# A change to a kernel

A Trainium2 kernel in raw Bass. Each change is traced through the code before it is run; then its result is given, and at the end why.

## The inputs

From the reference program:

~~~python
kernel_name = 'mk_adaln_d1_jaxref_r4_58890e'
_drawn_inputs = setup_inputs
def setup_inputs(seed: int=0):
    np.random.seed(seed)
    _w = jnp.asarray
    def _L0_attn_setup():
        import jax, jax.numpy as jnp
        import numpy as np
        B, T, EMB, HEADS = (4, 512, 256, 16)
        CHUNK = EMB // HEADS
        key = jax.random.key(seed)
        kx, kq, kk, kv, ku = jax.random.split(key, 5)
        s = CHUNK ** (-0.5)
        return {'x': jax.random.normal(kx, (B, T, EMB), jnp.float32), 'Wq': jax.random.normal(kq, (CHUNK, CHUNK), jnp.float32) * s, 'Wk': jax.random.normal(kk, (CHUNK, CHUNK), jnp.float32) * s, 'Wv': jax.random.normal(kv, (CHUNK, CHUNK), jnp.float32) * s, 'Wu': jax.random.normal(ku, (EMB, EMB), jnp.float32) * EMB ** (-0.5), 'bu': jnp.zeros((EMB,), jnp.float32)}
    _L0_attn_in = _L0_attn_setup()
    def _L0_ffn_setup():
        import jax, jax.numpy as jnp
        import numpy as np
        E = 16
        K = 4
        NG = 4
        TG = 2
        SCALE = 2.5
        NORM_TOPK = True
        H = 256
        I = 128
        SH_I = I * 2
        B, S = (2, 512)
        key = jax.random.key(seed)
        ks = jax.random.split(key, 9)
        def w(k, shape, fan_in):
            return jax.random.normal(k, shape, jnp.float32) * (1.0 / np.sqrt(fan_in))
        return {'hidden_states': jax.random.normal(ks[0], (B, S, H), jnp.float32), 'gate_w': w(ks[1], (E, H), H), 'gate_bias': jnp.zeros((E,), jnp.float32), 'Wg': w(ks[2], (E, I, H), H), 'Wu': w(ks[3], (E, I, H), H), 'Wd': w(ks[4], (E, H, I), I), 'Ws_g': w(ks[5], (SH_I, H), H), 'Ws_u': w(ks[6], (SH_I, H), H), 'Ws_d': w(ks[7], (H, SH_I), SH_I)}
    _L0_ffn_in = _L0_ffn_setup()
    _L0_c = _w((lambda *s: np.random.randn(*s).astype(np.float32) * 0.05)(1, 256))
    _L0_wmod = _w((lambda *s: np.random.randn(*s).astype(np.float32) * 0.05)(256, 6 * 256) * 256 ** (-0.5))
    _d = {'L0_attn_x': _L0_attn_in['x'], 'L0_attn_Wq': _L0_attn_in['Wq'], 'L0_attn_Wk': _L0_attn_in['Wk'], 'L0_attn_Wv': _L0_attn_in['Wv'], 'L0_attn_Wu': _L0_attn_in['Wu'], 'L0_attn_bu': _L0_attn_in['bu'], 'L0_ffn_gate_w': _L0_ffn_in['gate_w'], 'L0_ffn_gate_bias': _L0_ffn_in['gate_bias'], 'L0_ffn_Wg': _L0_ffn_in['Wg'], 'L0_ffn_Wu': _L0_ffn_in['Wu'], 'L0_ffn_Wd': _L0_ffn_in['Wd'], 'L0_ffn_Ws_g': _L0_ffn_in['Ws_g'], 'L0_ffn_Ws_u': _L0_ffn_in['Ws_u'], 'L0_ffn_Ws_d': _L0_ffn_in['Ws_d'], 'L0_c': _L0_c, 'L0_wmod': _L0_wmod}
    _x0 = _d['L0_attn_x']
    _d['L0_attn_x'] = jax.random.normal(jax.random.fold_in(jax.random.key(seed), 1), (1, 4096, 256), dtype=_x0.dtype)
    del _x0
    return _d
def setup_inputs(seed=0):
    import zlib
    import numpy as np
    out = dict(_drawn_inputs(seed))
    spreads = {'L0_attn_bu': (0.0, 0.1), 'L0_ffn_gate_bias': (0.0, 0.1)}
    factors = {}
    for name, (base, spread) in spreads.items():
        noise = np.random.default_rng([zlib.crc32(name.encode()), seed]).standard_normal(out[name].shape)
        drawn = base * np.exp(spread * noise) if base else spread * noise
        out[name] = jnp.asarray(drawn.astype(out[name].dtype))
    for name, factor in factors.items():
        out[name] = (out[name] * factor).astype(out[name].dtype)
    return out
~~~

## The kernel

This version passes the check below. Parts that the changes do not touch are left out, as marked.

~~~python
import itertools
from contextlib import ExitStack
import concourse.bass as bass
from concourse import mybir
F32 = mybir.dt.float32
F32R = mybir.dt.float32r
BF16 = mybir.dt.bfloat16
I32 = mybir.dt.int32
ALU = mybir.AluOpType
ACT = mybir.ActivationFunctionType
AX_X = mybir.AxisListType.X
P = 128
T = 4096
D = 256
H = 16
C = D // H
NS = D // P
NT = T // P
BW = 512
NB = T // BW
TPB = BW // P
# ... lines 22 to 25 left out
HG = H // NG4
RG = P // 2
ROWS = 3 * C
SROWS = ROWS + 1
VC = C + 1
E = 16
TOPK = 4
NG = 4
TG = 2
RSCALE = 2.5
I = 128
U = E + 2
WU = 2 * NS * I + D
EPG = E // NG
# ... lines 40 to 53 stand in the diff
        sp.wait_ge(t["s_recips"], 16 * n)
    sp.dma_start(t["lc"][:, :], d["sums"][0, n].rearrange("a (q m) -> (a q) m", m=HG * BW // P)).then_inc(t["s_lc"], 16)
def reciprocals(dve, t, n):
    dve.wait_ge(t["s_lc"], 16 * (n + 1))
    dve.reciprocal(t["lc"][:, :], t["lc"][:, :]).then_inc(t["s_recip"], 1)
def reciprocals_out(sp, t, d, n):
    sp.wait_ge(t["s_recip"], n + 1)
    sp.dma_start(d["sums"][1, n].rearrange("a (q m) -> (a q) m", m=HG * BW // P), t["lc"][:, :]).then_inc(t["s_recips"], 16)
def reciprocals_in(sp, t, d, n):
    sp.wait_ge(t["s_recips"], 16 * (n + 1))
    if n:
        sp.wait_ge(t["s_ym"], n)
    for a in range(HG):
        sp.dma_start(t["lb"][32 * a:32 * (a + 1), :], d["sums"][1, n, a:a + 1, :].broadcast_to([32, BW])
# ... lines 68 to 81 stand in the diff
    if b:
        eng.wait_ge(t["s_xg"], 16 * b)
    eng.dma_start(x_of(t, b), d["x"].rearrange("a (n p) c -> p (a n) c", p=P)[:, n:n + TPB, :]).then_inc(t["s_xg"], 16)
def x_of(t, b):
    return t["x"][:, TPB * (b % XR):TPB * (b % XR) + TPB, :]
def biased(pool, t, b):
    pool.wait_ge(t["s_xg"], 16 * (b + 1))
    pool.tensor_tensor(x_of(t, b), x_of(t, b), t["gab"][:, D:2 * D].unsqueeze(1).broadcast_to([P, TPB, D]),
                       ALU.add).then_inc(t["s_xb"], 1)
# ... lines 91 to 94 left out
def load_k_part(eng, t, d, G, ab, part, c0, c1, which):
    rows = d["ks"][part % 2, HG * C * G:HG * C * (G + 1), c0:c1]
    r0 = RG * ab + C * part
    eng.dma_start(t["K"][G % 2][r0:r0 + C, :, c0:c1].bitcast(F32),
                  rows.rearrange("(p g c) n -> g c p n", g=2, c=C)[ab]).then_inc(which, 16)
def load_q(eng, t, d, n):
    G, j = BLOCKS[n]
    for ab in range(2):
        for part in range(3):
            rows = d["qs"][part // 2, HG * C * G:HG * C * (G + 1), j * BW:(j + 1) * BW]
            r0 = RG * ab + C * part
            eng.dma_start(t["Q"][r0:r0 + C, n % QR, :, :].bitcast(F32),
                          rows.rearrange("(p g c) n -> g c p n", g=2, c=C)[ab]).then_inc(t["s_q"][n % QR], 16)
def stored(eng, t, c):
    eng.wait_ge(t["s_store"][c % 4], 16 * (c // 4 + 1))
def prepare(nc, t, d):
    with ExitStack() as ctx:
        def sb(name, shape, dt):
            return ctx.enter_context(nc.sbuf_tensor(name, shape, dt))
        def sem(name):
            return ctx.enter_context(nc.semaphore(name))
# ... lines 116 to 122 left out
        wrep = sb("wrep", [P, 3, C], F32)
        onb = t["od"][:, 0, 0:P].rearrange("p (h o) -> p h o", o=C)
        swap = t["gab"][:, 0:2 * P].rearrange("p (s n) -> p s n", n=P)
# ... lines 126 to 131 stand in the diff
        ve = sb("ve", [P, NT], F32)
        rstd = sb("rstd", [P, NT], F32)
        half = sb("half", [P, NT], F32)
        grow = t["od"][0:1, 0, :]
        burow = t["od"][0:1, 1, NT * 6:NT * 6 + D]
        gbt, gtmp = x[:, 0:3, :], x[0:1, TPB:TPB + 3, :]
        scolb = t["beyond"][:, 0:NS * P].rearrange("p (s n) -> p s n", n=P)
        t["ones"] = t["lb"][0:1, :]
# ... lines 140 to 144 left out
        modr = ctx.enter_context(nc.psum_tensor("modr", [P, BW], F32))
        s_c, s_wm, s_wr, s_bu = sem("c_in"), sem("wmod_in"), sem("wrep_in"), sem("bu_in")
        s_wm2 = sem("wmod_rest_in")
        s_x = [sem(f"x_in{g}") for g in range(4)]
        s_store = t["s_store"]
        s_pool, s_const, s_dve = sem("pool_chain"), sem("constants"), sem("dve_chain")
        s_silu, s_modp, s_mod = sem("silu_c"), sem("mod_psum"), sem("mod_ready")
        s_grow, s_bc, s_ve, s_rstd, s_xn = sem("ga_row"), sem("ga_bcast"), sem("ve"), sem("rstd"), sem("xn")
        s_ones, s_wide = sem("ones_row"), sem("silu_c_wide")
        s_tp, s_hT, s_wbd = sem("transposed"), sem("hT_ready"), sem("wbd_ready")
        s_qk, s_hi, s_lo = sem("qk_psum"), sem("high_part"), sem("low_part")
        s_vp, s_vc, s_v1 = sem("v_psum"), sem("v_copied"), sem("v_ones")
        GT = NT // 4
        chunks = [(b, 0, w) for b in range(NB) for w in range(2)] + [(0, 1, w) for w in range(2)]
        with nc.Block() as block:
            @block.sync
            def _(sp):
# ... lines 162 to 175 left out
                for c, (b, s, w) in enumerate(chunks):
# ... lines 177 to 180 left out
                    if c == 5:
                        stored(sp, t, 0)
# ... lines 183 to 188 stand in the diff
                def link(ins):
                    n[0] += 1
                    ins.then_inc(s_pool, 1)
                    pool.wait_ge(s_pool, n[0])
                def select(out, op, fill, base, pattern, channels):
                    link(pool.affine_select(out=out, in_=out, compare_op=op, fill=fill, base=base,
# ... lines 195 to 203 left out
                def power(g):
                    pool.wait_ge(s_ve, g + 1)
                    c0, c1 = g * GT, (g + 1) * GT
                    pool.tensor_tensor(rstd[:, c0:c1], ve[:, c0:c1], half[:, c0:c1], ALU.pow).then_inc(s_rstd, 1)
                    pool.wait_ge(s_rstd, g + 1)
# ... lines 209 to 226 left out
            def _(dve):
# ... lines 228 to 235 left out
                for w in range(3):
                    ins = dve.scalar_tensor_tensor(
                        out=wbd[:, w, :].rearrange("p (h o) -> p h o", o=C), in0=onb[:, :, :],
                        scalar=scale if w < 2 else 1.0, in1=wrep[:, w, :].unsqueeze(1).broadcast_to([P, P // C, C]),
                        op0=ALU.mult, op1=ALU.mult)
                ins.then_inc(s_wbd, 1)
                def modulation():
                    dve.wait_ge(s_modp, 1)
                    link(dve.tensor_copy(t["mod"][:, 0:4], modp[:, 0:4]))
# ... lines 245 to 252 stand in the diff
                    yield from floor_gate(gtmp[:, 0, :], gtmp)
                    yield dve.tensor_copy(grow[:, 0:D], gtmp[:, 0, :])
                    dve.wait_ge(s_bu, 16)
                    dve.tensor_tensor(grow[:, D:2 * D], gtmp[:, 0, :], burow[:, :], ALU.mult).then_inc(s_mod, 1)
                def floor_gate(src, b):
                    yield dve.tensor_scalar(b[:, 1, :], src, -1.0, None, ALU.mult)
                    yield dve.tensor_tensor(b[:, 1, :], b[:, 1, :], src, ALU.max)
                    yield dve.tensor_scalar(b[:, 2, :], src, 0.0, 2.0, ALU.is_ge, ALU.mult)
# ... lines 261 to 263 left out
                def statistics(g):
# ... lines 265 to 272 left out
                    dve.tensor_scalar(ve[:, ts[0]:ts[-1] + 1], mv[:, ts[0]:ts[-1] + 1, 1], EPS, None,
                                      ALU.add).then_inc(s_ve, 1)
                def normalised(b):
# ... lines 276 to 278 left out
                    for i in range(TPB * b, TPB * (b + 1)):
                        dve.tensor_scalar(xn[:, b % 2, i % TPB, :], x[:, i, :], mv[:, i, 0:1], rstd[:, i:i + 1],
                                          ALU.subtract, ALU.mult).then_inc(s_xn, 1)
# ... lines 282 to 307 left out
            def _(act):
# ... lines 309 to 315 left out
                act.wait_ge(s_mod, 1)
# ... lines 317 to 330 left out
                for c, (b, s, w) in enumerate(chunks):
# ... lines 332 to 336 left out
                    act.activation(hl[:, c % PR, 0, :], qk[c % QKR][:, :], ACT.Copy).then_inc(s_hi, 1)
# ... lines 338 to 340 left out
            def _(pe):
# ... lines 342 to 369 left out
                def gate_columns():
                    pe.wait_ge(s_wm2, 16)
                    pe.wait_ge(s_mod, 1)
# ... lines 373 to 398 left out
                pe.wait_ge(s_mod, 2)
# ... lines 400 to 415 left out
BLOCKS = [(G, j) for G in range(NG4) for j in (range(NB) if G % 2 == 0 else range(NB - 1, -1, -1))]
STEPS = [(G, j, k) for G, j in BLOCKS for k in key_order(j)]
FIRST = [i for i, step in enumerate(STEPS) if i == 0 or STEPS[i - 1][:2] != step[:2]]
LAST = [i - 1 for i in FIRST[1:]] + [len(STEPS) - 1]
NUMBER = {gj: n for n, gj in enumerate(BLOCKS)}
# ... lines 421 to 424 left out
    c0 = query_start(*STEPS[s][1:])
    return [(max(c0, h), h + BW // 2) for h in (0, BW // 2) if c0 < h + BW // 2]
# ... lines 427 to 433 stand in the diff
def clock(now):
    s = min(int(now), len(STEPS) - 1)
    return BEGINS[s] + (now - s) * (BEGINS[s + 1] - BEGINS[s])
def attention_order():
    jobs = []
    for n, (G, j) in enumerate(BLOCKS):
# ... lines 440 to 450 left out
    events, turned, chain = [], [], []
    ring, sent, asked, weighed = [0], [0], [0], [0]
    def fill(times):
        i = sum({"ST": 2, "X": 1}.get(kind, 0) for kind, e in events)
        events.append(("FILL", (i, times)))
# ... lines 456 to 459 left out
    def scores(now, most=len(jobs)):
        until = sent[0] + most
        while sent[0] < min(until, len(jobs)) and target(now) >= sent[0] + 1 - 1e-6:
            x, first, last = jobs[sent[0]]
# ... lines 464 to 473 left out
    def closing(now):
        before = len(events)
# ... lines 476 to 480 left out
        while chain and chain[0][0] <= clock(now):
            events.append(chain.pop(0)[1])
        return 1 if one else len(jobs)
    def weigh(now, upto_piece):
        while weighed[0] < upto_piece:
            s, h = pieces[weighed[0]]
            events.append(("PV", (s, h)))
            weighed[0] += 1
# ... lines 489 to 495 stand in the diff
    cut_at = cut_at[:3 * U]
# ... lines 497 to 501 left out
    for s, (G, j, k) in enumerate(STEPS):
        if s == K1_AT[0]:
            events.append(("K1", None))
# ... lines 505 to 511 stand in the diff
            events.append(("K", (0, K0_AT.index(s), None)))
        if s == WU_AT:
# ... lines 514 to 532 left out
        for u, at in enumerate(cut_at, NX):
            if s == at - 3:
                events.append(("WL", u))
            if s == at:
# ... lines 537 to 547 stand in the diff
        weigh(s, PIECES_BEFORE[s - 1] + 1 if s >= 1 else 0)
        scores(s + 1, closing(s + 1))
    weigh(len(STEPS), len(pieces))
    closing(len(STEPS) + 99)
    assert sent[0] == len(jobs) and not turned and not chain
    return events
def attend(nc, t, d):
    with ExitStack() as ctx:
        def sb(name, shape, dt):
            return ctx.enter_context(nc.sbuf_tensor(name, shape, dt))
        def sem(name):
            return ctx.enter_context(nc.semaphore("at_" + name))
# ... lines 560 to 566 left out
        od = t["od"]
# ... lines 568 to 570 left out
        S = [ctx.enter_context(nc.psum_tensor(f"S{i}", [P, 2, BW], F32)) for i in range(S_RING)]
        ST = [ctx.enter_context(nc.psum_tensor(f"ST{i}", [P, BW], F32)) for i in range(ST_BANKS)]
        O = ctx.enter_context(nc.psum_tensor("O", [P, BW], F32))
        s_piece = t["s_piece"]
        s_k = [None] + [sem(f"k{G}_in") for G in range(1, NG4)]
        s_q = t["s_q"]
        s_m = [sem(f"m_in{i}") for i in range(2)]
        s_ones, s_zero = t["s_ones"], sem("o_zero")
        s_full, s_free, s_nm = sem("s_full"), sem("s_free"), sem("nm_full")
        s_st, s_exp, s_pv, s_od = sem("st_full"), sem("exp_done"), sem("pv_done"), sem("od_done")
        s_tri = sem("triangle_cleared")
        s_pad, s_pads = sem("pad_made"), sem("pads_out")
        s_wl, s_wp, s_ws = sem("w_in"), sem("w_parts"), sem("w_out")
# ... lines 584 to 586 left out
        for kind, e in events:
# ... lines 588 to 594 left out
            def need(name, which, value):
                if value > reached.get(name, 0):
                    reached[name] = value
                    eng.wait_ge(which, value)
# ... lines 599 to 601 left out
        with nc.Block() as block:
            @block.sync
            def _(sp):
# ... lines 605 to 611 left out
                for kind, e in events:
                    if kind == "K1":
                        need("ones", s_ones[0], 16 * 2)
                        for g in range(2):
                            row = RG * g + ROWS
# ... lines 617 to 623 left out
                    elif kind == "L3":
                        reciprocals_out(sp, t, d, e)
                    elif kind == "L4":
                        reciprocals_in(sp, t, d, e)
                    elif kind == "L5":
                        heads_placed(sp, t, e, *BLOCKS[e])
                    elif kind == "LW":
# ... lines 631 to 636 stand in the diff
                        G, i, _ = e
                        if G > 1:
                            need("st", s_st, turns_upto(LAST[NB * (G - 1) - 1]))
                            need("ws", s_ws, 32 * NX)
                        if G:
                            load_k_part(sp, t, d, G, i // 3, i % 3, 0, T, s_k[G])
# ... lines 643 to 650 left out
                    elif kind == "M":
                        need("free", s_free, ring_of[("MT", e)] + 1)
                        for ab in range(2):
                            row = RG * ab + ROWS
# ... lines 655 to 679 left out
            def _(pool):
                need = needs(pool)
                for kind, e in events:
# ... lines 683 to 686 left out
                    elif kind == "PAD":
                        need("wl", s_wl, 16 * NX)
                        pool.memset(pad[:, 0:D + E], 0.0).then_inc(s_pad, 1)
                        pool.iota(pad[:, D + E:D + E + TPB * NG], [[P, TPB], [0, NG]], base=2 * T,
                                  channel_multiplier=1, allow_small_or_imprecise_dtypes=True).then_inc(s_pad, 1)
                    elif kind == "WP":
# ... lines 693 to 695 left out
                        if gated:
                            pool.tensor_tensor(wraw[:, :], wraw[:, :], t["gbB"][:, :], ALU.mult).then_inc(s_wp, 1)
# ... lines 698 to 701 left out
                    elif kind == "ST" and e[1] == 1:
                        s = e[0]
                        G, j, k = STEPS[s]
                        if k >= TPB * j:
# ... lines 706 to 708 left out
                            pool.affine_select(out=tri, in_=tri, compare_op=ALU.is_ge, fill=0.0, base=0,
                                               pattern=[[0, HG], [1, P]], channel_multiplier=-1).then_inc(s_tri, 1)
            @block.tensor
            def _(pe):
# ... lines 713 to 720 left out
                for kind, e in events:
                    if kind == "S":
                        slot, (n, p, r, c, w), first = e
                        G, j = BLOCKS[n]
# ... lines 725 to 745 left out
                    elif kind == "ST":
                        s, p = e
                        G, j, k = STEPS[s]
# ... lines 749 to 771 left out
                    elif kind == "PV":
                        s, h = e
                        G, j, k = STEPS[s]
# ... lines 775 to 795 left out
            def _(act):
                need = needs(act)
                for kind, e in events:
                    if kind == "ST":
                        s, p = e
                        G, j, k = STEPS[s]
# ... lines 802 to 809 left out
                    elif kind == "X":
                        i = turn_of["X", e]
                        need("st", s_st, i + 1)
                        need("wp", s_wp, 3 * e)
# ... lines 814 to 822 stand in the diff
                dve.memset(O[:, :], 0.0).then_inc(s_zero, 1)
                for kind, e in events:
                    if kind == "S":
                        slot, (n, p, r, c, w), first = e
                        need("full", s_full, slot + 1)
                        if first and n >= 2:
# ... lines 829 to 850 left out
                            dve.tensor_tensor(t["wu"][:, s, :], t["wu"][:, s, :], t["gab"][:, 0:D], ALU.mult
                                              ).then_inc(t["s_wus"], 1)
def project(nc, t, d, whole):
    with ExitStack() as ctx:
        def sb(name, shape, dt):
            return ctx.enter_context(nc.sbuf_tensor(name, shape, dt))
        def sem(name):
            return whole.enter_context(nc.semaphore(name))
        wu, gwT = t["wu"], t["gwT"]
# ... lines 860 to 866 left out
        r = t["routing"]
        pj = [ctx.enter_context(nc.psum_tensor(f"pj{i}", [P, BW], F32)) for i in range(2)]
# ... lines 869 to 875 stand in the diff
        s_route, s_pool = sem("router_chain"), sem("pool_chain2")
        s_gl, s_sig, s_mask, s_place = sem("gl"), sem("sigmoid"), sem("chosen"), sem("place")
        s_rows = sem("rows_ready")
        t["s_sig"], t["s_x1"], t["s_rows"] = s_sig, s_x1, s_rows
        s_xb, s_yT = t["s_xb"], t["s_yT"]
        s_const, s_xm, s_mul = sem("route_constants"), sem("x_normed"), sem("x_scaled")
        xe = t["xe"]
# ... lines 883 to 904 stand in the diff
            act.dma_start(r["bias"], d["gbias"].unsqueeze(0).broadcast_to([P, E])).then_inc(s_bias, 16)
            def sigmoid(g):
                act.wait_ge(s_gl, g + 1)
                act.activation(r["scores"][g], gl[g][:, 0:QT * E].rearrange("p (a n) -> p a n", n=E),
                               ACT.Sigmoid).then_inc(s_sig, 1)
            def normalised(b):
                act.wait_ge(s_rstd, b + 1)
                act.wait_ge(s_pj, 2 * min(b + 2, NB))
                for i in range(TPB):
                    act.activation(xe[:, TPB * b + i, 0:D], x_of(t, b)[:, i, :], ACT.Identity,
                                   scale=rstd[:, b % 2, i:i + 1], bias=down[:, b % 2, i:i + 1]).then_inc(s_xm, 1)
            def normed(b):
                for s in range(NS):
# ... lines 918 to 924 stand in the diff
                if 0 <= k - 2 < NB:
                    normed(k - 2)
                if k in (6, 10):
# ... lines 928 to 934 stand in the diff
                n[0] += 1
                ins.then_inc(s_pool, 1)
# ... lines 937 to 953 left out
            link(pool.affine_select(out=r["upto4"], in_=r["upto4"], compare_op=ALU.is_ge, fill=0.0,
                                    base=0, pattern=[[1, NG], [-1, NG]], channel_multiplier=0))
            pool.memset(r["carry"][:, 0, :], 0.0).then_inc(s_const, 1)
            def power(b):
                pool.wait_ge(s_ve, b + 1)
                pool.tensor_scalar(down[:, b % 2, :], mv[:, b % 2, :, 0], -1.0, None, ALU.mult)
# ... lines 960 to 972 stand in the diff
            n = [0]
# ... lines 974 to 988 left out
            def residual(b):
                dve.wait_ge(s_xb, b + 1)
                for i in range(2):
                    dve.wait_ge(s_pj, 2 * b + i + 1)
                    x = x_of(t, b)[:, 2 * i:2 * i + 2, :]
                    dve.tensor_tensor(x, x, pj[i][:, :].rearrange("p (a n) -> p a n", a=2),
                                      ALU.add).then_inc(s_x1r, 1)
                    route(3)
                dve.wait_ge(s_x1r, 2 * b + 2)
                for i in range(TPB):
                    dve.bn_stats(stats[:, b % 2, i, :], x_of(t, b)[:, i, :]).then_inc(s_dve, 1)
# ... lines 1000 to 1005 left out
                dve.tensor_scalar(ve[:, b % 2, :], mv[:, b % 2, :, 1], EPS, None, ALU.add).then_inc(s_ve, 1)
            def modulated(b):
# ... lines 1008 to 1011 left out
                dve.tensor_tensor(rows, rows, t["modB"][:, 1, :].unsqueeze(1).broadcast_to([P, TPB, D]),
                                  ALU.mult).then_inc(s_mul, 1)
                route(5)
                dve.wait_ge(s_mul, b + 1)
                dve.tensor_tensor(rows, rows, t["modB"][:, 0, :].unsqueeze(1).broadcast_to([P, TPB, D]),
                                  ALU.add).then_inc(s_xn, 1)
                route(5)
            def routed():
                dve.wait_ge(s_sig, 1)
                dve.wait_ge(s_bias, 16)
# ... lines 1022 to 1032 stand in the diff
                if k == 6:
                    routing["left"] = routed()
            route(6 * NT)
            dve.nop().then_inc(s_rows, 1)
        def tensor(pe):
            def proj(b):
                pe.wait_ge(s_yT, 16 * HG * (len(BLOCKS) - NB + b + 1))
# ... lines 1040 to 1069 left out
            for k in range(steps_in):
# ... lines 1071 to 1076 left out
                if k == 7:
                    pe.wait_ge(s_const, 1)
                    pe.wait_ge(s_mask, 1)
                    count_places(pe, t, 0, gl[0][:, QT * E:QT * (E + 2 * NG)]).then_inc(s_place, 1)
    return sync, scalar, gpsimd, vector, tensor
QT = 4 * TPB
# ... lines 1083 to 1157 left out
def place_rows(dve, t, g, counted):
    r = t["routing"]
    place, both, later = r["place"], r["both"], r["later"]
    within, sums = (counted[:, i * QT * NG:(i + 1) * QT * NG].rearrange("p (t e) -> p t e", e=NG) for i in range(2))
# ... lines 1162 to 1184 left out
    over, ntile, upto4, cum, past = (r[k] for k in ("over", "ntile", "upto4", "cum", "past"))
# ... lines 1186 to 1202 left out
    yield dve.scalar_tensor_tensor(out=r["row_f"], in0=r["skip"], scalar=float(BW), in1=r["row_f"],
                                   op0=ALU.mult, op1=ALU.add)
# ... lines 1205 to 1214 left out
def experts(nc, t, d, project_sync, project_scalar, project_gpsimd, project_vector, project_tensor):
# ... lines 1216 to 1219 left out
    for q, (kind, x) in enumerate(jobs):
# ... lines 1221 to 1230 left out
    for q, k, last in items:
# ... lines 1232 to 1240 left out
    with ExitStack() as ctx:
        def sb(name, shape, dt):
            return ctx.enter_context(nc.sbuf_tensor(name, shape, dt))
        def sem(name):
            return ctx.enter_context(nc.semaphore("ex_" + name))
        whi, wlo, xe = t["whi"], t["wlo"], t["xe"]
        xs = sb("xs", [P, TPB, XW], F32)
        xb = xs[:, :, 0:D]
# ... lines 1249 to 1263 left out
        ring = len(yab)
# ... lines 1265 to 1273 left out
        s_xs, s_xb, s_cws = sem("tile_in"), sem("block_in"), sem("cw_out")
        s_cwb = [sem(f"cw_in{k}") for k in range(EPG)]
        s_yab = [sem(f"pair_in{i}") for i in range(6)]
        s_sc, s_out, s_part = sem("rows_out"), sem("block_out"), sem("part_taken")
        s_tp, s_tpf, s_hi = sem("turned"), sem("turned_read"), sem("high")
        s_u, s_d, s_sg, s_pr, s_ahi, s_act = sem("up"), sem("down"), sem("silu"), sem("product"), sem("act_high"), sem("act_low")
        s_cu, s_z, s_pick, s_slot, s_idt = sem("weighted_up"), sem("z_ready"), sem("picked"), sem("slot_sum"), sem("slots")
        s_wu, s_wd, s_gx, s_pre, s_ab, s_sum = sem("up_copied"), sem("down_copied"), sem("gated"), sem("started"), sem("pair_a"), sem("summed")
        s_route, s_mask, s_table = sem("router_chain"), sem("chosen"), sem("table_ready")
        s_sig, s_x1, s_rows = t["s_sig"], t["s_x1"], t["s_rows"]
        def needs(eng):
            reached = {}
            def need(name, which, value):
                if value > reached.get(name, 0):
                    reached[name] = value
                    eng.wait_ge(which, value)
            return need
        with nc.Block() as block:
            @block.sync
            def _(sp):
                project_sync(sp)
                need = needs(sp)
                def load_block(b):
# ... lines 1297 to 1300 left out
                    sp.dma_start(xb, d["x1"][b].rearrange("p (i c) -> p i c", c=D)).then_inc(s_xb, 16)
                def load_tile(r):
# ... lines 1303 to 1308 left out
                    row = sp.value_load(t["tile_row"][0:1, r:r + 1], min_val=0, max_val=NG * T)
                    sp.dma_start(xs[:, :, :], d["lists"][bass.ds(row, BW), :].rearrange("(i p) c -> p i c", p=P)
                                 ).then_inc(s_xs, 16)
                def weights(r):
                    need("tpf", s_tpf, use_of[("C", job_of[("R", r)])] + 1)
                    sp.dma_start(d["cwt"][E * r:E * r + E, :], zw[:, :]).then_inc(s_cws, 16)
# ... lines 1315 to 1317 left out
                    row = sp.value_load(t["tile_cw"][0:1, r:r + 1], min_val=0, max_val=E * NTILES - EPG)
                    for k in range(EPG):
                        need("cu", s_cu, EPG * (r - 1) + k + 1)
                        src = d["cwt"][k:E * NTILES - EPG + k + 1, :][bass.ds(row, 1), :]
                        sp.dma_start(cwb[:, k, :], src.broadcast_to([P, BW])).then_inc(s_cwb[k], 16)
# ... lines 1323 to 1329 left out
                def store(b):
                    need("sum", s_sum, 2 * b + 2)
                    n = TPB * (NB - 1 - b)
# ... lines 1333 to 1340 stand in the diff
                load_tile(0)
                for r in range(NTILES):
# ... lines 1343 to 1353 left out
            def _(pool):
# ... lines 1355 to 1390 left out
                last = EPG * NTILES - 1
# ... lines 1392 to 1410 left out
            def _(pe):
# ... lines 1412 to 1437 left out
                def up(it):
                    q, k, last = items[it]
# ... lines 1440 to 1456 left out
                def down(it):
                    q, k, last = items[it]
# ... lines 1459 to 1533 left out
            def _(dve):
# ... lines 1535 to 1558 left out
                def begin(b):
# ... lines 1560 to 1566 left out
                    dve.tensor_tensor(rows, rows, xb, ALU.add).then_inc(s_pre, 1)
                def take(q):
                    kind, x = jobs[q]
                    need("tp", s_tp, written[("B", q)])
                    if kind == "S":
                        need("pre", s_pre, x + 1)
                        rows = xe[:, TPB * x:TPB * x + TPB, 0:D]
                        dve.tensor_tensor(rows, rows, tok, ALU.add).then_inc(s_tpf, 1)
# ... lines 1575 to 1582 left out
                def combine(h):
# ... lines 1584 to 1586 left out
                    dve.tensor_tensor(rows, rows, yab[h % ring][:, :, 0:D], ALU.add).then_inc(s_ab, 1)
                    need("ab", s_ab, h + 1)
                    dve.tensor_tensor(rows, rows, yab[h % ring][:, :, D:2 * D], ALU.add).then_inc(s_sum, 1)
# ... lines 1590 to 1607 left out
                for it, (q, k, last) in enumerate(items):
# ... lines 1609 to 1613 left out
                    if kind == "R":
                        need(f"cwb{k}", s_cwb[k], 16 * (x + 1))
                        m = tile_items.index(it)
                        dve.tensor_tensor(up, up, cwb[:, k, :], ALU.mult).then_inc(s_cu, 1)
                        need("cu", s_cu, m + 1)
                    need("sg", s_sg, it + 1)
                    dve.tensor_tensor(sg[:, it % 2, :], sg[:, it % 2, :], up, ALU.mult).then_inc(s_pr, 1)
# ... lines 1621 to 1637 left out
def build(nc, d):
    with ExitStack() as ctx:
        def sb(c, name, shape, dt):
            return c.enter_context(nc.sbuf_tensor(name, shape, dt))
# ... lines 1642 to 1647 left out
        big = sb(ctx, "big", [P, NT * XW], F32)
        t["h2"] = big[:, 0:NT * D].rearrange("p (b s n) -> p b s n", s=NS, n=BW)
# ... lines 1650 to 1668 stand in the diff
                t["maskh"] = sb(early, "maskh", [P, 2, P], BF16)
                t["wbd"] = sb(early, "wbd", [P, 3, P], F32)
                t["Q"] = sb(early, "Q", [P, QR, HG // 2, BW], F32R)
# ... lines 1672 to 1691 left out
def kernel(**inputs):
# ... lines 1693 to 1700 left out
    arrays = {
        "x": a["L0_attn_x"], "c": a["L0_c"], "wmod": a["L0_wmod"], "bu": a["L0_attn_bu"],
        "wrep": _np.tile(_np.stack([a[f"L0_attn_W{w}"].T for w in "qkv"], axis=1), (P // C, 1, 1)),
        "WuT": a["L0_attn_Wu"].T, "gwT": a["L0_ffn_gate_w"].T, "gbias": a["L0_ffn_gate_bias"],
# ... lines 1705 to 1708 left out
    nc = _bacc.Bacc("TRN2", target_bir_lowering=False, num_devices=1)
    d = {k[3:]: nc.dram_tensor(k, v.shape, mybir.dt.from_np(v.dtype), kind="ExternalInput").ap()
# ... lines 1711 to 1716 stand in the diff
        d[name] = nc.dram_tensor(name + "_parts", [U, P, WU], F32).ap()
    d["lists"] = nc.dram_tensor("lists", [NG * T + BW, XW], F32).ap()
    d["yr"] = nc.dram_tensor("yr", [2 * T + BW, D], F32).ap()
    d["cwt"] = nc.dram_tensor("cwt", [E * NTILES, BW], F32).ap()
    out = nc.dram_tensor("out_0", _OUT[0], mybir.dt.from_np(_np.dtype(_OUT[1])), kind="ExternalOutput").ap()
# ... lines 1722 to 1725 left out
~~~

## The check

Each version is built for the chip and then run in the instruction-level simulator with its race detector on. The run must end, and the outputs must be finite and agree with the reference within bounds. A version can fail by a data race, a semaphore race, a deadlock, NaN or inf, wrong values, a read of memory that it has not written, or a refusal by the build. The simulator fills memory that was never written with NaN and refuses most reads of bytes that still belong to an earlier tile. The race detector takes semaphore waits and drains, with what follows from them, as order. Queue order serves between TensorE's matmuls and transposes, except in the row-tile case below; on another engine it does not order a compute instruction's write after an earlier compute instruction's read, whatever the distance. It also counts as data races, when nothing orders them, two engines on one PSUM bank and 32-partition quadrant, reads included; two matmuls from different row tiles of one tiling mode into one bank and quadrant; and two Pool instructions in which different Q7 cores both read or both write the same 16 partitions, the cores being counted from each operand's start partition. A wait on an engine's compute instruction covers its earlier compute instructions. Most reads of SBUF or PSUM bytes last written under another tensor's name are refused, padding included.

## Change 1, to the kernel above

~~~diff
--- before.py
+++ after.py
@@ -40,14 +40,15 @@
 XW = D + E + NG
 NTILES = (T * TG + NG * (BW - 1)) // BW
 FILLS = (NG * T + BW) // P
-XR = 7
-FRONT = XR * TPB * D + NS * D + NS * E
+XR = 6
+FRONT = XR * TPB * D + NS * D + NS * E + 2 * D
+ODR = 3
 def row_of_ones(eng, t, slot, g):
     row = RG * g + ROWS
     return eng.dma_start(t["K"][slot][row:row + 1, :, :].rearrange("a p (m n) -> a (p m) n", n=BW).bitcast(F32),
                          t["ones"][0:1, :].unsqueeze(1).broadcast_to([1, HG // 2 * NB, BW]))
 def sums_out(sp, t, d, n):
-    sp.dma_start(d["sums"][0, n], t["od"][C:P:32, n % 2, :]).then_inc(t["s_sums"], 16)
+    sp.dma_start(d["sums"][0, n], t["od"][C:P:32, n % ODR, :]).then_inc(t["s_sums"], 16)
 def sums_in(sp, t, d, n):
     sp.wait_ge(t["s_sums"], 16 * (n + 1))
     if n:
@@ -68,14 +69,14 @@
                      ).then_inc(t["s_lb"], 16)
 def scaled_heads(pool, t, n):
     pool.wait_ge(t["s_lb"], 16 * HG * (n + 1))
-    pool.tensor_tensor(t["od"][:, n % 2, :], t["od"][:, n % 2, :], t["lb"][:, :], ALU.mult).then_inc(t["s_ym"], 1)
+    pool.tensor_tensor(t["od"][:, n % ODR, :], t["od"][:, n % ODR, :], t["lb"][:, :], ALU.mult).then_inc(t["s_ym"], 1)
 def heads_placed(sp, t, n, G, j):
     sp.wait_ge(t["s_ym"], n + 1)
     if n:
         sp.wait_ge(t["s_yT"], 16 * HG * n)
     for a in range(HG):
         row = HG * C * (G % 2) + C * a
-        sp.dma_start(t["yT"][row:row + C, NB - 1 - j, G // 2, :], t["od"][32 * a:32 * a + C, n % 2, :]
+        sp.dma_start(t["yT"][row:row + C, NB - 1 - j, G // 2, :], t["od"][32 * a:32 * a + C, n % ODR, :]
                      ).then_inc(t["s_yT"], 16)
 def load_x(eng, t, d, b):
     n = TPB * (NB - 1 - b)
@@ -126,6 +127,7 @@
         wbd = t["wbd"]
         hT = t["h2"]
         V = t["V"]
+        modB = t["od"][:, 2, :].rearrange("p (k n) -> p k n", n=D)
         xn = sb("xn", [P, 2, TPB, D], F32)
         stats = t["od"][:, 1, 0:NT * 6].rearrange("p (i n) -> p i n", n=6)
         mv = sb("mv", [P, NT, 2], F32)
@@ -183,6 +185,8 @@
                         load_q(sp, t, d, 0)
                         stored(sp, t, 1)
                         load_k(sp, t, d, 0, 0, BW, t["s_piece"][0])
+                sp.wait_ge(s_mod, 2)
+                sp.dma_start(d["modrow"], modB[0:1, :, :].rearrange("a k n -> a (k n)")).then_inc(t["s_modrow"], 16)
             @block.gpsimd
             def _(pool):
                 n = [0]
@@ -245,8 +249,8 @@
                     dve.tensor_scalar(t["mod"][:, 2:4], t["mod"][:, 2:4], 1.0, None, ALU.add).then_inc(s_mod, 1)
                 def gates():
                     dve.wait_ge(s_modp, 2)
-                    yield dve.tensor_copy(t["modB"][:, 0, :], modr[:, 0:D])
-                    yield dve.tensor_scalar(t["modB"][:, 1, :], modr[:, D:2 * D], 1.0, None, ALU.add)
+                    yield dve.tensor_copy(modB[:, 0, :], modr[:, 0:D])
+                    yield dve.tensor_scalar(modB[:, 1, :], modr[:, D:2 * D], 1.0, None, ALU.add)
                     yield from floor_gate(modp[:, 0:D], gbt)
                     yield dve.tensor_copy(t["gbB"][:, :], gbt[:, 0, :])
                     yield dve.tensor_copy(gtmp[:, 0, :], modp[0:1, D:2 * D])
@@ -427,7 +431,7 @@
 PIECES_BEFORE = [sum(len(halves(i)) for i in range(s)) for s in range(len(STEPS) + 1)]
 DIAGONALS_BEFORE = [sum(k >= TPB * j for G, j, k in STEPS[:s]) for s in range(len(STEPS) + 1)]
 CHAIN = (("L1", 2.0), ("L2", 4.5), ("RL", 7.0), ("L3", 7.2), ("L4", 9.5), ("YM", 12.5), ("L5", 14.0))
-CARRIED = 2
+CHAIN_OF = {len(BLOCKS) - 2: 5, len(BLOCKS) - 1: 0}
 WU_AT = FIRST[3 * NB] + 40
 X_AT = [WU_AT + 6 * (b + 1) for b in range(XR)]
 BEGINS = [sum(0.65 + 2.1 * (BW - query_start(j, k)) / BW for G, j, k in STEPS[:s]) for s in range(len(STEPS) + 1)]
@@ -489,7 +493,7 @@
             if s in LAST and h == len(halves(s)) - 1:
                 events.append(("OD", LAST.index(s)))
                 n = LAST.index(s)
-                chain.extend((clock(now) + after, (kind, n)) for kind, after in CHAIN if n < len(BLOCKS) - CARRIED)
+                chain.extend((clock(now) + after, (kind, n)) for kind, after in CHAIN[:CHAIN_OF.get(n, len(CHAIN))])
                 chain.sort(key=lambda x: x[0])
     cut_at = [s for n, (G, j) in enumerate(BLOCKS) for s in range(FIRST[n] + 9, FIRST[n] + TPB * (j + 1) - 2, 4)
               if s > LATE_AT[-1] + 6]
@@ -505,7 +509,7 @@
         if s in K1_AT:
             events.append(("K", (1, K1_AT.index(s), None)))
         for G2 in (2, 3):
-            first = LAST[NUMBER[(G2 - 2, 7 if G2 == 2 else 0)]] + 4
+            first = LAST[NUMBER[(G2 - 2, 7 if G2 == 2 else 0)]] + (4 if G2 == 2 else 40)
             if 0 <= s - first < 6:
                 events.append(("K", (G2, s - first, None)))
         if s in K0_AT:
@@ -537,11 +541,15 @@
                 events.append(("WP", u))
             if s == at + 3:
                 events.append(("WS", u))
+        if s >= FIRST[-2]:
+            fill(1 if s < FIRST[-1] else 2)
         if s >= 2 and s - 2 in LAST:
             weigh(s, PIECES_BEFORE[s - 1])
         events.append(("ST", (s, 0)))
         weigh(s, PIECES_BEFORE[s - 1] if s >= 2 else 0)
         scores(s + 0.5, closing(s + 0.5))
+        if s >= FIRST[-2]:
+            fill(1 if s < FIRST[-1] else 2)
         events.append(("ST", (s, 1)))
         if s in LAST:
             ask(LAST.index(s) + 1)
@@ -631,6 +639,9 @@
                         need("st", s_st, turns_upto(LAST[3 * NB - 1]))
                         sp.dma_start(t["wu"], d["WuT"].rearrange("(s p) n -> p s n", p=P)).then_inc(t["s_wu"], 16)
                         sp.dma_start(t["gwT"], d["gwT"].rearrange("(s p) n -> p s n", p=P)).then_inc(t["s_gw"], 16)
+                        need("modrow", t["s_modrow"], 16)
+                        sp.dma_start(t["modB"].rearrange("p k n -> p (k n)"), d["modrow"].broadcast_to([P, 2 * D])
+                                     ).then_inc(t["s_modB"], 16)
                     elif kind == "LX":
                         load_x(sp, t, d, e)
                     elif kind == "K":
@@ -814,9 +825,11 @@
                         act.activation(wraw[:, :], ST[i % ST_BANKS][:, 0:D], ACT.Copy).then_inc(s_wl, 16)
                     elif kind == "OD":
                         need("pv", s_pv, PIECES_BEFORE[LAST[e] + 1])
-                        if e >= 2:
-                            need("yT", t["s_yT"], 16 * HG * (e - 1))
-                        act.activation(od[:, e % 2, :], O[:, :], ACT.Copy).then_inc(s_od, 1)
+                        if e >= ODR:
+                            need("yT", t["s_yT"], 16 * HG * (e - ODR + 1))
+                        if e == 2:
+                            need("modrow", t["s_modrow"], 16)
+                        act.activation(od[:, e % ODR, :], O[:, :], ACT.Copy).then_inc(s_od, 1)
             @block.vector
             def _(dve):
                 need = needs(dve)
@@ -869,7 +882,7 @@
         tpx = [ctx.enter_context(nc.psum_tensor(f"tpx{i}", [P, BW], F32)) for i in range(2)]
         gl = [ctx.enter_context(nc.psum_tensor(f"gl{i}", [P, BW], F32)) for i in range(2)]
         s_wu, s_wus, s_gw, s_bias = t["s_wu"], t["s_wus"], t["s_gw"], sem("bias_in")
-        s_x1 = [sem("x1_out_first"), sem("x1_out_rest")]
+        s_x1 = [sem("x1_out0"), sem("x1_out1"), sem("x1_out_rest")]
         s_dve, s_half = sem("dve_chain2"), sem("half_ready")
         s_pj, s_x1r = sem("pj"), sem("x1_ready")
         s_ve, s_rstd, s_xn, s_tpx, s_h2 = sem("ve_ready"), sem("rstd_ready"), sem("xn_ready"), sem("tpx"), sem("h2_ready")
@@ -883,22 +896,22 @@
         steps_in = NB + 3
         late, last = len(BLOCKS) - 2, len(BLOCKS) - 1
         def sync(sp):
-            sums_out(sp, t, d, late)
-            sums_in(sp, t, d, late)
             sums_out(sp, t, d, last)
-            reciprocals_out(sp, t, d, late)
-            reciprocals_in(sp, t, d, late)
-            sums_in(sp, t, d, last)
-            heads_placed(sp, t, late, *BLOCKS[late])
-            reciprocals_out(sp, t, d, last)
-            reciprocals_in(sp, t, d, last)
-            heads_placed(sp, t, last, *BLOCKS[last])
             for i, u in enumerate([E, E + 1, *range(E)]):
                 sp.dma_start(t["whi"][:, u, :].bitcast(F32), d["whi"][u]).then_inc(t["s_w"][0 if i < 2 else 1], 16)
                 sp.dma_start(t["wlo"][:, u, :].bitcast(F32), d["wlo"][u]).then_inc(t["s_w"][0 if i < 2 else 1], 16)
+                if i == 2:
+                    sums_in(sp, t, d, last)
+                if i == 4:
+                    heads_placed(sp, t, late, *BLOCKS[late])
+                    reciprocals_out(sp, t, d, last)
+                if i == 6:
+                    reciprocals_in(sp, t, d, last)
+                if i == 9:
+                    heads_placed(sp, t, last, *BLOCKS[last])
                 if i == 7:
                     for b in range(XR, NB):
-                        sp.wait_ge(s_x1[0], 16)
+                        sp.wait_ge(s_x1[b - XR], 16)
                         sp.wait_ge(s_xm, TPB * (b - XR + 1))
                         load_x(sp, t, d, b)
         def scalar(act):
@@ -918,7 +931,7 @@
                     act.wait_ge(s_tpx, NS * b + s + 1)
                     act.activation(h2[:, b % 2, s, :], tpx[s][:, :], ACT.Copy).then_inc(s_h2, 1)
                 act.wait_ge(s_x1r, 2 * (b + 1))
-                act.dma_start(d["x1"][b], x_of(t, b).rearrange("p a n -> p (a n)")).then_inc(s_x1[min(b, 1)], 16)
+                act.dma_start(d["x1"][b], x_of(t, b).rearrange("p a n -> p (a n)")).then_inc(s_x1[min(b, 2)], 16)
             for k in range(steps_in):
                 if 0 <= k - 1 < NB:
                     normalised(k - 1)
@@ -928,7 +941,8 @@
                     sigmoid((k - 6) // 4)
             act.wait_ge(s_bias, 16)
             act.wait_ge(s_x1[0], 16)
-            act.wait_ge(s_x1[1], 16 * (NB - 1))
+            act.wait_ge(s_x1[1], 16)
+            act.wait_ge(s_x1[2], 16 * (NB - 2))
         def gpsimd(pool):
             n = [0]
             def link(ins):
@@ -960,13 +974,14 @@
                 link(pool.tensor_tensor(rstd[:, b % 2, :], ve[:, b % 2, :], half[:, :], ALU.pow))
                 pool.tensor_tensor(down[:, b % 2, :], down[:, b % 2, :], rstd[:, b % 2, :], ALU.mult
                                    ).then_inc(s_rstd, 1)
-            scaled_heads(pool, t, late)
-            power(0)
-            scaled_heads(pool, t, last)
-            for b in range(1, NB):
+            for b in range(NB):
                 power(b)
-                if b == NB - 2:
-                    biased(pool, t, NB - 1)
+                if b == 0:
+                    scaled_heads(pool, t, late)
+                if b == 2:
+                    scaled_heads(pool, t, last)
+                if b + XR - 2 in range(XR, NB):
+                    biased(pool, t, b + XR - 2)
             pool.wait_ge(s_rows, 1)
             scatter(pool, t, d, 0)
         def vector(dve):
@@ -1022,11 +1037,11 @@
                 yield from choose(dve, t, 0, s_mask)
                 dve.wait_ge(s_place, 1)
                 yield from place_rows(dve, t, 0, gl[0][:, QT * E:QT * (E + 2 * NG)])
-            reciprocals(dve, t, late)
+            dve.wait_ge(t["s_modB"], 16)
             for k in range(steps_in):
                 if k < NB:
                     residual(k)
-                if k == 0:
+                if k == 1:
                     reciprocals(dve, t, last)
                 if 0 <= k - 1 < NB:
                     modulated(k - 1)
@@ -1333,8 +1348,9 @@
                     sp.dma_start(d["out"][n:n + TPB, :, :].rearrange("i p c -> p i c"),
                                  xe[:, TPB * b:TPB * b + TPB, 0:D]).then_inc(s_out, 16)
                 need("sig", s_sig, 2)
-                need("x1", s_x1[0], 16)
-                need("x1rest", s_x1[1], 16 * (NB - 1))
+                need("x10", s_x1[0], 16)
+                need("x11", s_x1[1], 16)
+                need("x1rest", s_x1[2], 16 * (NB - 2))
                 for b in range(FIRST_S):
                     load_block(b)
                 need("table", s_table, 1)
@@ -1650,19 +1666,19 @@
         t["beyond"] = big[:, NT * D:NT * XW]
         t["yT"] = t["h2"]
         t["xe"] = big[:, :].rearrange("p (i n) -> p i n", n=XW)
-        for name in ("sums", "lc", "recip", "recips", "lb", "ym", "yT", "wu", "wus", "gw", "xb", "xg"):
+        for name in ("sums", "lc", "recip", "recips", "lb", "ym", "yT", "wu", "wus", "gw", "xb", "xg", "modrow", "modB"):
             t["s_" + name] = ctx.enter_context(nc.semaphore("at_" + name))
         with ExitStack() as mid:
-            t["od"] = sb(mid, "od", [P, 2, BW], F32)
+            t["od"] = sb(mid, "od", [P, ODR, BW], F32)
             t["lb"] = sb(mid, "lb", [P, BW], F32)
             t["lc"] = sb(mid, "lc", [P, HG * BW // P], F32)
             t["gab"] = sb(mid, "gab", [P, 2 * D], F32)
-            t["modB"] = sb(mid, "modB", [P, 2, D], F32)
             with ExitStack() as there:
                 front = sb(there, "front", [P, FRONT], F32)
             t["x"] = front[:, 0:XR * TPB * D].rearrange("p (i n) -> p i n", n=D)
             t["wu"] = front[:, XR * TPB * D:XR * TPB * D + NS * D].rearrange("p (s n) -> p s n", n=D)
-            t["gwT"] = front[:, XR * TPB * D + NS * D:FRONT].rearrange("p (s n) -> p s n", n=E)
+            t["gwT"] = front[:, XR * TPB * D + NS * D:FRONT - 2 * D].rearrange("p (s n) -> p s n", n=E)
+            t["modB"] = front[:, FRONT - 2 * D:FRONT].rearrange("p (k n) -> p k n", n=D)
             with ExitStack() as early:
                 t["K"] = [sb(early, "K0", [P, HG // 2, T], F32R)]
                 t["idh"] = sb(early, "idh", [P, 2, P], BF16)
@@ -1711,6 +1727,7 @@
          for k, v in arrays.items()}
     for name in ("qs", "ks"):
         d[name] = nc.dram_tensor(name, [2, H * C, T], F32).ap()
+    d["modrow"] = nc.dram_tensor("modrow", [1, 2 * D], F32).ap()
     d["sums"] = nc.dram_tensor("sums", [2, len(BLOCKS), HG, BW], F32).ap()
     d["x1"] = nc.dram_tensor("x1", [NB, P, TPB * D], F32).ap()
     for name in ("whi", "wlo"):
~~~

### Trace

1. The hunks, in order.
 - Constants: `XR` 7→6, `FRONT` gains `2 * D`, new `ODR = 3`. `sums_out`, `scaled_heads` and `heads_placed` index `od` by `n % ODR`.
 - `prepare`: `modB` becomes a view of `od[:, 2, :]`. SP waits `s_mod >= 2`, then stores row 0 to `d["modrow"]`, incrementing `s_modrow`. `gates()` writes that view.
 - `CHAIN_OF` replaces `CARRIED`: block 30 keeps five chain entries (L1, L2, RL, L3, L4), block 31 none. The K load for G2=3 starts at +40. `fill` is added in the last two blocks.
 - LW also waits `s_modrow` and broadcasts `modrow` into `t["modB"]`, incrementing `s_modB`. `OD` uses three slots, with a modrow wait at e == 2.
 - `project`: `s_x1` has three semaphores; sync order, Pool order and `biased` change; Vector waits `s_modB` and runs `reciprocals(last)` at k == 1.
 - `experts`: waits match. `build`: `od` is [P,3,BW], `modB` moves to the tail of `front`.

2. Space. `od` grows 2048 bytes per partition and the old `modB` (2048) goes, so the mid level is level. `FRONT` loses 4·256 floats and gains 512: 7·1024+512+32=7712 becomes 6·1024+512+32+512=7200. So `front` shrinks by 2048 bytes. `gwT` spans 6656 to 6688, which is NS·E=32 floats, and `modB` spans 6688 to 7200. The shapes close.

3. `front` is made under `there`, which closes at once, and `early` then allocates K0, idh, and so on over the same bytes. Does `modB` at the tail overlap early tensors still in use when LW writes it? Its float range is 6688–7200, bytes 26752–28800. K0 is [P, HG//2, T] F32R; `heads_placed` places HG heads at 32-partition steps over 128 partitions, so HG=4, and K0 is 2·4096·4=32768 bytes. So all of `front` lies inside K0. LW waits `need("st", s_st, turns_upto(LAST[3 * NB - 1]))`, so the G=2 score matmuls, the last readers of `t["K"][0]`, are done. G=3 uses slot 1. K0's writers were loads whose completion those matmuls waited for. The new `modB` DMA follows in the same SP branch and inherits this wait.

4. Is the broadcast's source ready? `need("modrow", t["s_modrow"], 16)` stands directly before it; only one DMA increments that semaphore, so 16 means landed. The source `d["modrow"]` is [1,512], broadcast to [128,512]; the destination is `p (k n)`, [128,512]. The source store reads `modB[0:1]` as [1,512]. Each destination element is named once. Legal.

5. Is `modB` in `od[:, 2, :]` clean inside `prepare`? Other `od` users there are `onb` and `grow` (slot 0), `stats` and `burow` (slot 1). Slot 2 is untouched by those. `gates()` yields modB writes before the grow writes, whose last instruction increments `s_mod`; the first `s_mod` increment is in `modulation()`. So 2 comes from the grow multiply, which is later on Vector, and a wait covers earlier instructions. The SP read at `s_mod >= 2` is ordered. Does SP issue anything later in `prepare` that Vector depends upon? The new wait is the last thing in the printed sync body, at function level after the chunk loop. The gates depend on `s_modp` 2 from the tensor engine, which waits `s_wm2` loaded by a DMA whose issuer is in unprinted lines. The end position in SP's stream cannot hold back its earlier issues.

6. `od` in attend: OD 0, 1, 2 write slots 0, 1, 2. Slot 2's earlier reader is the modrow DMA, closed by `if e == 2: need("modrow", ...)`. Its Vector writers precede that DMA. Slots 0 and 1 hold `onb`, `stats`, `grow`; their conditions are unaltered. At e=3, slot 0 requires block 0 placed: 16·4·(3−3+1)=64, and `heads_placed(0)` gives 4 DMAs of 16 = 64. At e=31, slot 1 (31%3=1), last used by block 28, requires 64·29. At e=30, slot 0, requires 64·28, block 27. Each requires only blocks up to 28, whose full chain is still in attend, since `CHAIN_OF.get(n, 7)` cuts only 30 and 31. `heads_placed` waits `64*n` before issuing, so the count cannot be filled by a later block.

7. Do slot readers all precede the write? `sums_out(n)` reads od rows; `scaled_heads(n)` follows lb, recips, sums by waits; `heads_placed(n)` follows `s_ym`. All before `s_yT`. The sums DMA for n completes before `sums_in(n)`, so its read is closed. No deadlock by queue position: chain entries are time-sorted and SP meets L5 of n before L1 of n+3 if the chain is under three blocks long. Early blocks are short: for j=0, k runs four steps, diagonal. BLOCKS for G=0 goes j=0..7, then G=1 7..0, so j=0 blocks adjoin at 15 and 16 (G=1 j=0, G=2 j=0).

8. Could events order an OD(n+3) before L5(n)? That alone is no deadlock: ACT waits at OD(n+3) and SP proceeds to L5(n) unless an SP instruction earlier needs ACT's later work. Chain order by time: L1(n+1) at clock+2 etc.; L1(n+3) at clock(n+3)+2 needs OD(n+3), which needs L5(n) at clock(n)+14. If three blocks take under 12 time units, L1(n+3) sorts before L5(n) on SP, and it would hang. Blocks 14,15,16,17 have j=1,0,0,1. `BEGINS` per step: 0.65 + 2.1·(fraction). j=0: four steps, query starts 0,128,256,384 presumably: 2.6+2.1·2.5=7.85. From block 14's end to block 17's end: 7.85+7.85+ j=1 (4 full ·2.75=11 +7.85=18.85)=34.6. Blocks 15 to 18 longer. Start: 0→3 longer still. At the end: block 31's G is 3, so j descends: 30 is j=1, 31 is j=0. The 12-unit limit is never approached, and old two-slot spacing was tighter: 14→16 is 15.7.

9. L1 in the event list must wait `s_od`; that line is unprinted (L1, L2 branch). For block 30: L1, L2, RL, L3, L4 at +2 to +9.5. Block 31 is 7.85 long, so L4(30) at 9.5 falls after its start; `closing(len(STEPS)+99)` drains `chain` via `clock`, and `assert ... not chain` must hold. `clock(now)` with s=min(now, last) extrapolates 99 steps. Drained. RL is Vector's `reciprocals`, so block 30's reciprocal is in attend, and `project` drops `reciprocals(dve, t, late)`. Counts: `s_recip` reaches 31 there, `last` waits s_lc 16·32.

10. Project sync order: sums_out(31): does it wait OD(31)? It carries no wait, but attend's Block end separates them. Then sums_in(31): waits s_sums 16·32, then for n, `s_recips` 16·31 — met by L3(30). reciprocals on Vector waits s_lc. Then `heads_placed(30)` waits `s_ym >= 31`, given by Pool's scaled_heads(30), which waits `s_lb` 16·4·31, from L4(30). Fine. `reciprocals_out(31)` waits `s_recip` 32: Vector's k == 1, after `residual(1)`. `reciprocals_in(31)` waits recips and `s_ym` 31, then heads_placed(31) waits `s_ym` 32.

11. Cyclic wait? `residual(0)` waits `s_pj`, from proj(0) which waits `s_yT >= 64*(32-8+0+1)=64*25`. Block 24 is j=7, G=3; NB−1−j = 0, so b=0 ↔ block 24, available. Vector k=0 residual(0) also waits `s_xb >= 1` (bias in attend or later). k=1: residual(1) needs yT for block 25, available. Then reciprocals(31). b=6 needs block 30, b=7 needs 31. Loop inner order for SP: i=2 sums_in, 4 heads(30), reciprocals_out, 6 in, 7 load_x for b=6,7, 9 heads(31).

12. At i=7 SP waits: b=6: `s_x1[0] >= 16`, `s_xm >= 4*(6-6+1)=4`; b=7: `s_x1[1] >= 16`, `s_xm >= 8`. `heads_placed(31)` is at i=9, after. x1[1] is stored by ACT `normed(1)` at k=3. It needs tpx of block 1, h2, `s_x1r >= 4`. ACT's normalised(b) waits `s_pj >= 2*min(b+2, 8)`: at k=3, normalised(2) precedes normed(1) and waits s_pj 8, i.e. proj(3), block 27. Block 27 is placed. proj(3) also needs pj banks free, from residual(2). PE order is hidden but steps keep k. Pool: power(0), scaled(30), power(1), power(2), scaled(31). scaled(31) waits s_lb from reciprocals_in(31), at i=6 before i=7's wait. power(2) needs ve from residual(2), which needs proj(2): available. Is scaled(31) blocked by anything SP does later? No, lb(31) needs recips ← Vector k=1. No cycle.

13. biased: b + 4 in {6,7}: b=2 → biased(6), b=3 → biased(7). biased(6) waits `s_xg >= 16*7`, load_x(6) waits `s_xg >= 16*6`. Attend's X_AT has XR=6 loads and biased for 0..5. Do these need power(3)? No: power(0), (1). biased(7) follows power(3): needs s_x1[1] at ACT k=3, which follows normalised(2), needing s_rstd 3, power(2), done before. Good. It needs SP to have reached it. power(4) then runs.

14. x slot reuse: b=6 occupies slot 0, last users: ACT's normalised(0) read (s_xm 4), x1 store read (s_x1[0]), Vector's bn_stats (before ve → rstd → xm). Closed. b=7, slot 1: s_xm 8, s_x1[1] 16. `s_x1[2]` collects b=2..7: 6·16 = 16·(NB−2); matches waits. `gab` read by biased is intact.

15. whi/wlo placement: weights now start loading immediately, before heads_placed(30). Previously all sums and heads work came first. Where do whi and wlo live? Their allocation is unprinted (1672–1691). If they overlap `od`, `lb`, `lc`, `gab` (mid) or yT, hazards would arise, but the old order had weight DMAs alongside biased(7)'s `gab` read and modB in mid, so mid was live during the weight loads before. `od` and `lb` were also in the same stack level as `gab`. `front`, whose bytes the early level shared, is live too. The first two units' timing versus attend's readers: attend's Block ended beforehand.

16. The `xe` overlap: normalised writes `xe[:, TPB*b+i, 0:D]`, and `xe` and `yT` share `big`. XW = 256+16+4 = 276; xe block b covers floats 1104b to 1104b+1104, yT b covers 1024b to 1024b+1024. xe row 4b+3's 0:D ends at 1104b+1084. Block b's xe reaches into yT b+1 (for b=6: 6624–7708 overlaps yT 6 and 7, the latter from 7168). b=5: 5520–6604 overlaps yT 5 and 6. b=4 ends 5500, yT 5 at 5120. So ACT waits s_pj 2·min(b+2,8), reading done through b+1. Is the heads_placed write into yT 6/7 late enough not to overwrite xe? yT 7's write (7168+) precedes proj(7), which normalised(6) waits for. yT 6 (6144+) precedes proj(6), awaited by normalised(5). Closed. `normalised(4)` waits proj(5), ends 5500 <6144. Closed.

17. Who reads `s_yT`? PE waits 64*(25+b): b=6 → 64·31, block 30; b=7 → 64·32. The count cannot be met by others as heads_placed(31) first waits 64·31. Now Vector deadlock: `route(...)` with `s_place` and s_sig is unaltered, and k=6 follows residual(6). ACT normalised(4), k=5, waits s_pj 12; normalised(5) waits 14 = proj(6) ← heads(30), i=4. Good.

18. `reciprocals(last)` on `lc`: waits s_lc 16·32; SP issues sums_in at i=2 with no wait beyond sums and recips 31. Pool's scaled(30) after power(0) reads lb(30); reciprocals_in(31) waits `s_ym >= 31`. od slot for 30 is 0, for 31 is 1; `heads_placed(30)` reads slot 0. No clash.

19. `s_modB`: Vector waits 16 before its first read in `modulated`, both multiplies and adds on Vector. modB is read under `front`'s name, written by DMA there. Is `front` reused for early tensors afterward? K0 has no G=3 load: slots G%2, so only G=0,2. G2=3 goes to slot 1. At +40 its load starts: first = LAST[block (1,0)=15] + 40; block 16 begins then. G=2 has 8 blocks with Σ4(j+1)=144 steps, so K(3) is issued by 46 steps after, well before FIRST[24]. It waits `turns_upto(LAST[15])`. Did LW at FIRST[24]+40 stay after? Yes. SP at +40 meets no wait on itself.

20. The `fill` additions: extra ("FILL", (i, times)) events, PE-only dummies with branches unprinted. `i = sum(ST: 2, X: 1)`, called before ("ST",(s,0)), and between the ST events; the count by ST gives 2 for each event. Between the two, i is consistent with the turn index: the fill presumably writes the ST bank of the upcoming turn, before the actual matmul with start. The existing function is called elsewhere likewise (lines unprinted). If turn i's bank needs an ACT release wait, that branch carries it or not out of sight.

21. Weighing. No finding survived. The riskiest new access is the reuse of `od[:, 2, :]` as modB's birthplace, closed by `if e == 2: need("modrow", t["s_modrow"], 16)`, and next the DMA into K0's bytes, closed by LW's `need("st", ...)`. Remaining doubt: hidden FILL branch, the placement of whi/wlo, and hidden branches that still index `od` or hard-code slot 2. The forecast is a pass.

Verdict before the run: it passes the check (chance of passing: 77 in 100).

### Result

The version passed the check. It also gave the right result on a Trainium2 chip.

## Why change 1 passed

A near version failed with a data race:

~~~text
RaceCondition: Single-core race (core 0)
WRITE(front) without proper synchronization with prior op READ(front) that updates x1_out_rest to 16, but this WRITE only waited on x1_out_rest >= 0. Both are SDMA packets (numbered per (queue, engine) ring, over the whole run, in the order their producers registered them): prior is packets on HWDGE queue of Activation (qActDynamicHW) engines 0,1,2,3,4,5,6,7,8,9,10,11,12,13,14,15 (#4 on engine 0); current is packets on HWDGE queue of SP (qSPDynamicHW) engines 0,1,2,3,4,5,6,7,8,9,10,11,12,13,14,15 (#1046 on engine 0): different DMA queues, and nothing but a waited semaphore orders packets acros [cut]
[cut]
~~~

From that version to this one:

~~~diff
--- before.py
+++ after.py
@@ -883,5 +883,5 @@
         gl = [ctx.enter_context(nc.psum_tensor(f"gl{i}", [P, BW], F32)) for i in range(2)]
         s_wu, s_wus, s_gw, s_bias = t["s_wu"], t["s_wus"], t["s_gw"], sem("bias_in")
-        s_x1 = [sem("x1_out_first"), sem("x1_out_rest")]
+        s_x1 = [sem("x1_out0"), sem("x1_out1"), sem("x1_out_rest")]
         s_dve, s_half = sem("dve_chain2"), sem("half_ready")
         s_pj, s_x1r = sem("pj"), sem("x1_ready")
@@ -912,5 +912,5 @@
                 if i == 7:
                     for b in range(XR, NB):
-                        sp.wait_ge(s_x1[0], 16)
+                        sp.wait_ge(s_x1[b - XR], 16)
                         sp.wait_ge(s_xm, TPB * (b - XR + 1))
                         load_x(sp, t, d, b)
@@ -932,5 +932,5 @@
                     act.activation(h2[:, b % 2, s, :], tpx[s][:, :], ACT.Copy).then_inc(s_h2, 1)
                 act.wait_ge(s_x1r, 2 * (b + 1))
-                act.dma_start(d["x1"][b], x_of(t, b).rearrange("p a n -> p (a n)")).then_inc(s_x1[min(b, 1)], 16)
+                act.dma_start(d["x1"][b], x_of(t, b).rearrange("p a n -> p (a n)")).then_inc(s_x1[min(b, 2)], 16)
             for k in range(steps_in):
                 if 0 <= k - 1 < NB:
@@ -942,5 +942,6 @@
             act.wait_ge(s_bias, 16)
             act.wait_ge(s_x1[0], 16)
-            act.wait_ge(s_x1[1], 16 * (NB - 1))
+            act.wait_ge(s_x1[1], 16)
+            act.wait_ge(s_x1[2], 16 * (NB - 2))
         def gpsimd(pool):
             n = [0]
@@ -1348,6 +1349,7 @@
                                  xe[:, TPB * b:TPB * b + TPB, 0:D]).then_inc(s_out, 16)
                 need("sig", s_sig, 2)
-                need("x1", s_x1[0], 16)
-                need("x1rest", s_x1[1], 16 * (NB - 1))
+                need("x10", s_x1[0], 16)
+                need("x11", s_x1[1], 16)
+                need("x1rest", s_x1[2], 16 * (NB - 2))
                 for b in range(FIRST_S):
                     load_block(b)
~~~

The likeliest place to break is the reload of `x` inside `front`. With `XR = 6`, the loop `for b in range(XR, NB)` runs for 6 and 7. By `x_of`, block 7 lands in slot 7 % 6 = 1, which ACT's `act.dma_start(d["x1"][b], ...)` still reads for block 1.

The version that passes keeps `sp.wait_ge(s_x1[b - XR], 16)`. Block 6 waits on `x1_out0` and block 7 on `x1_out1`, and by `s_x1[min(b, 2)]` each of these counts one store only.

The near version waited `s_x1[0]` for both reloads, while block 1's store incremented `x1_out_rest`. Its message says exactly this: a WRITE of `front` from SP's queue, a prior READ on Activation's queue that takes `x1_out_rest` to 16, and a wait of only `>= 0`. The message names no block, but 16 is that semaphore's first count, and block 1's store is the first to increment it.

The rule is in the message and in the Trainium skill's DMA page: different queues give no order between their DMAs, only the full completion count does. The page also wants one semaphore per in-flight slot, which the split provides for the two slots that are reloaded. Waiting `s_x1[1] >= 16` in the near version was not run; there blocks 1 to 7 shared that semaphore.

`s_xm` covers ACT's compute read, not the store. The final waits still add up: 16, 16 and 16·6 = 96.

The trace in hindsight. Steps 12 and 14 decided it: in "b=7, slot 1: s_xm 8, s_x1[1] 16" the second wait is the one whose absence raced in the near version, which had the first.

Step 19 is false in "block 16 begins then": block 16 begins at `LAST[15] + 1`, whereas G2 = 3 starts loading at `LAST[15] + 40`. Its conclusion stands, as the load waits `turns_upto(LAST[15])`.

Step 8 took `query_start` and `key_order` by guess, step 15 the placement of `whi` and `wlo`, and step 20 the FILL branch. The pass settles the doubts about FILL, that placement and hidden uses of `od` for this check; the chip run gave the right result too.

To carry over. When a ring of DMA-loaded slots shrinks and its stores are on another queue than its reloads, list every slot now reloaded and check that each reload follows a wait that covers the store that last read that slot, not merely the first slot's store.
